# A change to a kernel

A Trainium2 kernel in raw Bass. Each change is traced through the code before it is run; then its result is given, and at the end why.

## The inputs

The reference program's inputs, by name, type and shape:

~~~text
x: float32 [8, 128, 512]
ctx_4096: float32 [8, 128, 512]
L0_attn_w_in: float32 [1284, 512]
L0_attn_conv_w: float32 [768, 4]
L0_attn_conv_b: float32 [768]
L0_attn_A_log: float32 [4]
L0_attn_D: float32 [4]
L0_attn_dt_bias: float32 [4]
L0_attn_w_out: float32 [512, 512]
L0_attn_ln1_w: float32 [512]
L0_attn_ln2_w: float32 [512]
L0_attn_gate_w: float32 [1792, 512]
L0_attn_up_w: float32 [1792, 512]
L0_attn_down_w: float32 [512, 1792]
L0_ffn_W_up: float32 [512, 512]
L0_ffn_gate_w: float32 [4, 512]
L0_ffn_expert_bias: float32 [4]
L0_ffn_lora_A: float32 [4, 8, 512]
L0_ffn_lora_B: float32 [4, 512, 8]
~~~

## The kernel

This version passes the check below. Parts that the changes do not touch are left out, as marked.

~~~python
from contextlib import ExitStack
import concourse.bass as bass
from concourse import mybir
F32 = mybir.dt.float32
F32R = mybir.dt.float32r
U8 = mybir.dt.uint8
BF16 = mybir.dt.bfloat16
ALU = mybir.AluOpType
ACT = mybir.ActivationFunctionType
AX = mybir.AxisListType
LN_EXP = "natural_log_exp_and_others"
P = 128
D = 512
DC = D // P
B = 8
L = 128
TOK = B * L
HALF = TOK // 2
HB = B // 2
H = 4
INTER = 1792
NM = INTER // P
# ... lines 23 to 26 left out
CH = 1024
# ... lines 28 to 34 left out
N_GROUP = NM
# ... lines 36 to 42 left out
WD_SET = tuple(moving for _, moving in PRODUCTS)
# ... lines 44 to 47 left out
RAW_AT = 0
SETS_AT = RAW_AT + 2 * CH
STATION_AT = SETS_AT + N_SET * 2 * CH
SIDE_AT = STATION_AT + 7 * CH
ARENA = SIDE_AT + 4 * CH
# ... lines 53 to 72 left out
def base_load(i):
    return wd_load(NM // 2) + i
def landed(n):
    return 16 * sum(raw_slot(i) == raw_slot(n) for i in range(n + 1))
def made(g, n):
    return SEQ.index((g, n)) + 1
def group_made(g):
    return max(made(g, n) for n in range(7))
def build(nc, x, ctx, ctxT, wstream, conv_w, conv_b, a_log, d_skip, dt_bias, ln1_w, ln2_w,
          gate_lora, expert_bias, lora_b, out):
    es = ExitStack()
    with es:
        def sb(name, shape, dt=F32):
            return es.enter_context(nc.sbuf_tensor(name, shape, dt))
        def sem(name):
            return es.enter_context(nc.semaphore(name))
        arena = -(-nc.sbuf_base // 32) * 32
        sb("arena", [P, 4 * ARENA], U8)
        def at(name, word, shape, dt=F32):
            return nc.alloc_sbuf_tensor_at(name, shape, dt, offset=arena + 4 * word)
        sets_t = at("sets", SETS_AT, [P, N_SET * 2 * CH], F32R)
        setsS = sets_t[:, :].rearrange("p (m s c n) -> p m s c n", m=N_SET, s=2, c=2)
        wdS = sets_t[:, :].rearrange("p (m s n) -> p m s n", m=N_SET, s=2)
        colsT = sets_t[:, B22 * 2 * CH:B22 * 2 * CH + 2 * 2 * DC * HALF] \
            .rearrange("p (b s c t) -> p b s c t", b=2, s=2, c=DC)
        sets = at("sets_f32", SETS_AT, [P, N_SET * 2 * CH])[:, :] \
            .rearrange("p (m s c n) -> p m s c n", m=N_SET, s=2, c=2)
        station_t = at("station", STATION_AT, [P, 2 * 2 * NM * P], F32R)
        groupS = station_t[:, :].rearrange("p (b s n) -> p b s n", b=2, s=2)
        hidS = groupS
        yS = station_t[:, 0:3 * CH].rearrange("p (b s n) -> p b s n", b=3, s=2)
        ringS = station_t[:, 3 * CH:7 * CH].rearrange("p (b s n) -> p b s n", b=2, s=2)
        side_t = at("side", SIDE_AT, [P, 4 * CH], F32R)
        sideS = side_t[:, :].rearrange("p (s n) -> p s n", s=2)
        side = at("side_f32", SIDE_AT, [P, 4 * CH])
        raw = at("raw", RAW_AT, [P, RAW, CH])
# ... lines 109 to 116 stand in the diff
        u2u3 = (tmp[:, 6 * D:7 * D], side[:, 4 * D:5 * D])
        u4 = (side[:, 5 * D:6 * D], side[:, 6 * D:7 * D])
        c22 = (side[:, 2 * D:3 * D], side[:, 3 * D:4 * D])
        szT = big[:, 0:4096].rearrange("p (h t) -> p h t", h=H)
        lb = big[0:3 * E * RANK, 0:D]
        cT = big[:, 4096:8192].rearrange("p (h t) -> p h t", h=H)
        xT = big[:, 8192:9216]
        bT = big[:, 9216:10240]
        dI = big[:, 10240:10752].rearrange("p (h q) -> p h q", h=H)
        dec = big[:, 10752:11776].rearrange("p (b h q) -> p b h q", b=2, h=H)
        negcs = big[0:H, 11776:12800]
        spare = big[:, 12800:13312].bitcast(BF16)
        sq_out = spare[:, 0:D]
        future = spare[:, D:2 * D].rearrange("p (h q) -> p h q", h=H)
        ln2r = big[:, 13824:14336]
        hid = big[:, :].rearrange("p (t n) -> p t n", t=B)
        hn = tmp[:, 0:1024].rearrange("p (b n) -> p b n", b=2)
        acc = tmp[:, 1024:2048].rearrange("p (b n) -> p b n", b=2)
        ln1row = acc[0:1, 0, :]
        dt_row = tmp[0:H, 2048:3072]
        sel = tmp[0:H, 3072:3584].rearrange("p (h q) -> p h q", h=H)
        u1 = tmp[:, 0:512]
        u2 = tmp[:, 512:1536].rearrange("p (b n) -> p b n", b=2)
        u3 = tmp[:, 1536:2048]
        qT = tmp[:, 2048:2560]
# ... lines 142 to 148 stand in the diff
        idle = dec[:, 0, 0:2, :].bitcast(BF16)
        xb = sb("xb", [P, 2, P + 2 * H])
        ident = sb("ident", [P, P])
        identb = sb("identb", [P, P], BF16)
        ones = sb("ones", [H, P])
        small = sb("small", [P, 23])
        epsc = small[:, 0:1]
        onec = small[:, 1:2]
        cw = sb("cw", [P, N_CONV, 4])
        cb = sb("cb", [P, N_CONV])
        dsk = small[:, 5:5 + H]
        dtb = small[0:H, 2:3]
        alog = small[0:H, 3:4]
        expa = small[0:H, 4:5]
        ga = sb("ga", [P, DC, E + E * RANK])
        zmT = sb("zmT", [3 * E * RANK, P], F32R)
        lbS = sb("lbS", [3 * E * RANK, D], F32R)
        eb = sb("eb", [P, E])
        codes = sb("codes", [P, E])
        ssq = sb("ssq", [P, 2, B])
        rst = sb("rst", [P, 2, B])
        mv = small[:, 17:23].rearrange("p (k s) -> p k s", k=3)
        lrs = small[:, 9:12]
        sm = small[:, 12:15]
        gm = small[:, 15:17]
        LN1_BANK = 7
        bank = [es.enter_context(nc.psum_tensor(f"bank{i}", [P, D], F32)) for i in range(8)]
        x_in = [sem(f"x_in{t}") for t in range(B)]
        const_in, taps_in = sem("const_in"), sem("taps_in")
        ln1_in, ln1_ps = sem("ln1_in"), sem("ln1_ps")
        raw_in = [sem(f"raw_in{i}") for i in range(RAW)]
        ctx_in = [sem(f"ctx_in{i}") for i in range(2)]
        stored = sem("stored")
        pool_setup = sem("pool_setup")
        zm_clear = sem("zm_clear")
        vec_setup = sem("vec_setup")
        idle_ok = sem("idle_ok")
        expa_ok = sem("expa_ok")
        w_hi = sem("w_hi")
        w0_hi, w0_lo, dt_lo = sem("w0_hi"), sem("w0_lo"), sem("dt_lo")
        w_lo = sem("w_lo")
        sq1, lr1, rs1, hn1 = sem("sq1"), sem("lr1"), sem("rs1"), sem("hn1")
        hT_ps, hT_hi, hT_lo = sem("hT_ps"), sem("hT_hi"), sem("hT_lo")
        ip_done, z_done = sem("ip_done"), sem("z_done")
        sp_rest, sp_sum, sp_abs, sp_relu, sp_exp, sp_ln = sem("sp_rest"), sem("sp_sum"), sem("sp_abs"), sem("sp_relu"), sem("sp_exp"), sem("sp_ln")
        dt_ok, a_ok, cs_ok = sem("dt_ok"), sem("a_ok"), sem("cs_ok")
        cv_init, cv_tap, cv_done = sem("cv_init"), sem("cv_tap"), sem("cv_done")
        s1_done, xb_ok, dec_exp = sem("s1_done"), sem("xb_ok"), sem("dec_exp")
        att_ok, attd_ok, y_ps, y_gated = sem("att_ok"), sem("attd_ok"), sem("y_ps"), sem("y_gated")
        y_hi, y_lo = sem("y_hi"), sem("y_lo")
        op_done, h_ok, hx_ok = sem("op_done"), sem("h_ok"), sem("hx_ok")
        sq2, lr2, rs2, hn2 = sem("sq2"), sem("lr2"), sem("rs2"), sem("hn2")
        h2_ps, h2_hi, h2_lo = sem("h2_ps"), sem("h2_hi"), sem("h2_lo")
        gu_done, sg_ok, hid_ok = sem("gu_done"), sem("sg_ok"), sem("hid_ok")
        h2_f32, t_lo_last = sem("h2_f32"), sem("t_lo_last")
        t_step, t_f32, t_hi, t_lo = sem("t_step"), sem("t_f32"), sem("t_hi"), sem("t_lo")
        g_sum, g_hi, g_lo = sem("g_sum"), sem("g_hi"), sem("g_lo")
        st_done, st_p1, st_u2, st_u4, st_u3 = sem("st_done"), sem("st_p1"), sem("st_u2"), sem("st_u4"), sem("st_u3")
        st_c22, st_c12, st_c21, st_c11 = sem("st_c22"), sem("st_c12"), sem("st_c21"), sem("st_c11")
        consumed = (st_p1, st_u2, st_c22, st_u3, st_c12, st_c21, st_c11)
        gate_ok, up11_ok, up_ok = sem("gate_ok"), sem("up11_ok"), sem("up_ok")
        wd_hi, wd_lo, wd_lo2 = sem("wd_hi"), sem("wd_lo"), sem("wd_lo2")
        bw_hi, bw_lo = sem("bw_hi"), sem("bw_lo")
        hid0_hi, hid0_lo = sem("hid0_hi"), sem("hid0_lo")
        lb_ok = sem("lb_ok")
        hid_hi, hid_lo, down_ps = sem("hid_hi"), sem("hid_lo"), sem("down_ps")
# ... lines 215 to 220 stand in the diff
        zmT_ps, zmT_ok, ffn_ps = sem("zmT_ps"), sem("zmT_ok"), sem("ffn_ps")
        block = es.enter_context(nc.Block())
        def tok(b):
            return bass.ts(b, L)
        def token_cols(t, part):
            return colsT[:, t // HB, part, :, bass.ts(t % HB, P)]
        def h2_sets(t):
            return slice(B12, B22 + 1) if t % 2 else slice(B11, B21 + 1)
        def h2_cols(t, part):
            return setsS[:, h2_sets(t), part, :, bass.ts(t // 2, P)]
        def h2_rows(t):
            if t < B - 2:
                first = T3 if t % 2 else T1
                return sets[:, first:first + 2, 0, :, bass.ts(2 if t < 2 else 3, P)]
            return tmp[:, bass.ds((4 + t - (B - 2)) * D, D)].rearrange("p (g c q) -> p g c q", g=2, c=2)
        def h2_bank(t):
            return 4 if t < B - 2 else t
        def h2_turned(t):
            return bank[h2_bank(t)][:, :].rearrange("p (g c q) -> p g c q", g=2, c=2)
        def classic(ab, odd, part, c):
            first = B12 if odd else B11
            return setsS[:, first + c // 2, part, c % 2, bass.ts(ab, HALF // 2)]
        def t_rows(i):
            return sets[:, T1:T4 + 1, 1, :, bass.ts(i, P)]
        def t_cols(i, part):
            return setsS[:, T1:T4 + 1, part, :, bass.ts(i, P)]
        def hid_block(m, odd):
            return hid.rearrange("p (i two) n -> p two i n", two=2)[:, odd, :, bass.ts(m, P)]
        def hid_half(m, ab):
            return hid[:, HB * ab:HB * (ab + 1), bass.ts(m, P)].rearrange("p (i two) n -> p two i n", two=2)
        def by_parity(ap):
            return ap.rearrange("p (two i n) -> p two i n", two=2, i=2)
        def product_bank(g, n):
            return bank[RING[SEQ.index((g, n)) % 8]][:, :]
        def wd(part, k):
            return wdS[:, WD_SET[k // 2], part, bass.ts(k % 2, D)]
        def half(hf):
            return bass.ts(hf, HALF)
        def blocks(ap):
# ... lines 260 to 265 stand in the diff
                sp.dma_start(raw[:, raw_slot(n), :], wstream[n]).then_inc(raw_in[raw_slot(n)], 16)
            def load_rows(t0, t1):
                for t in range(t0, t1):
                    sp.dma_start(rows[:, t, :], x[t]).then_inc(x_in[t], 16)
            load_rows(0, 1)
            sp.dma_start(ln1row, ln1_w.partition_broadcast(1)).then_inc(ln1_in, 16)
            load_rows(1, HB)
            load_chunk(0)
            load_chunk(1)
            load_rows(HB, HB + 2)
            for dst, src in ((alog[:, :], a_log), (dtb[:, :], dt_bias), (cw[:, :, :], conv_w), (cb[:, :], conv_b)):
                sp.dma_start(dst, src).then_inc(taps_in, 16)
            load_rows(HB + 2, B)
            load_chunk(2)
            for dst, src in ((dsk[:, :], d_skip.partition_broadcast(P)),
                             (ln2r, ln2_w.partition_broadcast(P)), (ga[:, :, :], gate_lora),
                             *((lb[bass.ts(i, E * RANK), :], lora_b) for i in range(3)),
                             (eb[:, :], expert_bias.partition_broadcast(P))):
                sp.dma_start(dst, src).then_inc(const_in, 16)
            load_chunk(3)
            for n in range(RAW, LOOP_CHUNK):
                sp.wait_ge(w_lo, n - RAW + 1)
                load_chunk(n)
            for g in range(G0, N_GROUP):
                n = group_load(g)
                if n < LOOP_CHUNK + 2:
                    sp.wait_ge(w_lo, n - 1)
                elif n < LOOP_CHUNK + RAW:
                    sp.wait_ge(gu_done, 4)
                    sp.wait_ge(t_f32, HB)
                else:
                    sp.wait_ge(g_sum, 4 * (g - RAW - G0 + 1))
                    sp.wait_ge(g_lo, 4 * (g - RAW - G0) + 2)
                first = LOOP_CHUNK + 3 * (g // 2 - 1) + 1
                sp.dma_start(raw[:, raw_slot(n), :].rearrange("p (a n) -> p a n", a=2),
                             wstream[first:first + 2, :, bass.ts(g % 2, D)].rearrange("a p n -> p a n")) \
# ... lines 302 to 307 left out
            for j in range(NM // 2):
# ... lines 309 to 315 left out
            for i in range(2):
                n = base_load(i)
                wait_wd_lo(sp, NM // 2 - RAW + i)
                sp.dma_start(raw[:, raw_slot(n), :], wstream[LOOP_CHUNK + 3 * (NM // 2 - 1) + 1 + i]) \
                    .then_inc(raw_in[raw_slot(n)], 16)
            for t in range(B):
                sp.wait_ge(hid_lo, t + 1)
                if t >= 2:
                    sp.wait_ge(ctx_in[t % 2], 32 * (t // 2))
                keyT, key = context(t)
                sp.dma_start(keyT, ctxT[t]).then_inc(ctx_in[t % 2], 16)
                sp.dma_start(key, ctx[t]).then_inc(ctx_in[t % 2], 16)
            sp.wait_ge(stored, 16 * B)
        @block.gpsimd
        def _(pool):
# ... lines 331 to 345 left out
            def lo_part(n, dst, hi):
                pool.wait_ge(w_hi, n + 1)
                pool.tensor_tensor(dst, raw[:, raw_slot(n), :], hi.bitcast(F32), ALU.subtract).then_inc(w_lo, 1)
            for q in range(2):
                q_ = bass.ts(q, D)
                pool.wait_ge(w0_hi, q + 1)
                pool.tensor_tensor(ringS[:, 0, 1, q_], raw[:, raw_slot(0), q_], ringS[:, 0, 0, q_].bitcast(F32),
                                   ALU.subtract).then_inc(w0_lo, 1)
# ... lines 354 to 359 left out
            for n in range(1, IN_CHUNKS):
                lo_part(n, ringS[:, n % 2, 1, :], ringS[:, n % 2, 0, :])
                if n == 2:
# ... lines 363 to 366 left out
                    pool.tensor_tensor(lbS[third, :], lb[third, :], lbS[third, :].bitcast(F32), ALU.subtract) \
# ... lines 368 to 378 left out
            def t_low(i):
                pool.wait_ge(t_hi, i + 1)
                pool.tensor_tensor(t_cols(i, 1), t_rows(i), t_cols(i, 0).bitcast(F32), ALU.subtract).then_inc(t_lo, 1)
            skip(0)
            for i in range(2):
                lo_part(OUT_CHUNK + i, sideS[:, 1, bass.ts(i, CH)], sideS[:, 0, bass.ts(i, CH)])
# ... lines 385 to 393 left out
            def weight_sums(g):
# ... lines 395 to 404 left out
                pool.tensor_tensor(s3, a11, a21, ALU.subtract).then_inc(g_sum, 1)
                pool.wait_ge(g_sum, 4 * i + 1)
                pool.tensor_tensor(s2, s1, a11, ALU.subtract).then_inc(g_sum, 1)
                pool.wait_ge(g_sum, 4 * i + 3)
                pool.tensor_tensor(s4, a12, s2, ALU.subtract).then_inc(g_sum, 1)
# ... lines 410 to 415 left out
            def wd_low(j):
                n = wd_load(j)
                pool.wait_ge(wd_hi, j + 1)
                pool.tensor_tensor(wdS[:, WD_SET[j], 1, :], raw[:, raw_slot(n), :],
                                   wdS[:, WD_SET[j], 0, :].bitcast(F32), ALU.subtract).then_inc(wd_lo2, 1)
# ... lines 421 to 444 left out
        def three_pass(pe, ps, a_hi, a_lo, b_hi, b_lo, first, last):
            pe.matmul(ps, a_hi, b_lo, start=first, stop=False)
            pe.matmul(ps, a_hi, b_hi, start=False, stop=False)
            return pe.matmul(ps, a_lo, b_hi, start=False, stop=last)
        @block.tensor
        def _(pe):
# ... lines 451 to 457 left out
            def in_proj(n, parts=1, part=0):
# ... lines 459 to 466 left out
                pe.wait_ge(hT_lo, HB * hf + (part + 1) * HB // parts)
# ... lines 468 to 477 left out
                q = bass.ts(part, width)
                for c in range(DC):
                    if m == 0:
                        for s in (1, 0):
                            mm = pe.matmul(bank[IN_BANK[n]][:, bass.ts(part, width)], w[:, 0, bass.ts(c, P)],
                                           colsT[:, hf, s, c, q], start=(c == 0 and s == 1), stop=(c == DC - 1 and s == 0))
                        continue
                    mm = three_pass(pe, bank[IN_BANK[n]][:, bass.ts(part, width)], w[:, 0, bass.ts(c, P)],
                                    w[:, 1, bass.ts(c, P)], colsT[:, hf, 0, c, q], colsT[:, hf, 1, c, q],
                                    c == 0, c == DC - 1)
                if part == parts - 1:
# ... lines 489 to 520 left out
            def out_proj(b):
# ... lines 522 to 527 left out
                for c in range(DC):
                    mm = three_pass(pe, bank[2 + b % 2][:, :],
# ... lines 530 to 540 left out
            def half_block(par, ab, g, odd):
                for c in range(DC):
                    col = g * D + c * P
                    mm = three_pass(pe, bank[4 * par + 2 * ab + g][:, bass.ts(odd, HALF // 2)],
# ... lines 545 to 553 left out
            def keep_warm(count, bk, weights, values):
                for _ in range(count):
# ... lines 556 to 606 left out
            def strassen(g, n):
# ... lines 608 to 617 left out
                for c in range(2):
                    w = bass.ds(a * HALF_K + c * P, P)
                    mm = three_pass(pe, product_bank(g, n), groupS[:, buf, 0, w], groupS[:, buf, 1, w],
# ... lines 621 to 639 left out
            def down(t, par, seg, first_use, segs=SEGS):
# ... lines 641 to 650 left out
                        pe.wait_ge(ln_u[0], t - 1)
                for k in range(k0, k1):
                    if first_tile and k % 2 == 0:
                        if k // 2 in POOL_WD:
                            pe.wait_ge(wd_lo2, POOL_WD.index(k // 2) + 1)
                        else:
                            pe.wait_ge(wd_lo, k // 2 - sum(i < k // 2 for i in POOL_WD) + 1)
                    if first_tile and k == NM - 2:
                        pe.wait_ge(hid_lo, 1)
                    mm = three_pass(pe, bank[par][:, :], hidS[:, par, 0, bass.ts(k, P)],
                                    hidS[:, par, 1, bass.ts(k, P)], wd(0, k), wd(1, k), k == 0, k == NM - 1)
                if k1 == NM:
                    mm.then_inc(down_ps, 1)
            def turn_x1(t):
                pe.wait_ge(ln_out[0], t + 1)
                for c in range(DC):
                    mm = pe.transpose(bank[2][:, bass.ts(c, P)], u1[:, bass.ts(c, P)], ident[:, :])
                mm.then_inc(q_ps, 1)
            def turn_halves(t, src, ready, banks, done):
                pe.wait_ge(ready, t + 1)
                for c in range(DC):
                    mm = pe.transpose(bank[banks[c // 2]][:, bass.ts(c % 2, P)], src[:, bass.ts(c, P)], ident[:, :])
                    if c % 2 == 1:
                        mm.then_inc(done, 1)
            def attend(t, par, halves=False):
                pe.wait_ge(q_ok, t + 1)
                pe.wait_ge(ctx_in[par], 16 * (t + 2 - par))
                keyT, _ = context(t)
                for c in range(DC):
                    if halves and c == 2:
                        pe.wait_ge(q_ok, t + 2)
                    mm = pe.matmul(bank[4][:, 0:P], qT[:, bass.ts(c, P)], blocks(keyT)[:, c, :],
                                   start=(c == 0), stop=(c == DC - 1))
                mm.then_inc(sc_ps, 1)
            def turn_ex(t):
# ... lines 686 to 694 stand in the diff
                    mm = pe.transpose(bank[3][:, bass.ts(c, P)], u2[:, par, bass.ts(c, P)], ident[:, :])
                mm.then_inc(x2_ps, 1)
            def route(t, bk=7, halves=False):
                pe.wait_ge(x2_ok, t + 2 if halves else t + 1)
                for c in range(DC):
                    mm = pe.matmul(bank[bk][:, 0:E + E * RANK], x2T[:, bass.ts(c, P)], ga[:, c, :],
                                   start=(c == 0), stop=(c == DC - 1))
                mm.then_inc(route_ps, 1)
            def base(t, first_use=False, bk=6, halves=False):
                pe.wait_ge(x2_lo, t + 1)
                if first_use:
                    pe.wait_ge(bw_lo, 2)
                elif bk == 6:
                    pe.wait_ge(ln_u[2], t)
                for c in range(DC):
                    if halves and c == 2:
                        pe.wait_ge(x2_lo, t + 2)
                    q, k = bass.ts(c, P), bass.ts(c, D)
                    three_pass(pe, bank[bk][:, :], x2S[:, 0, q], x2S[:, 1, q], sideS[:, 0, k], sideS[:, 1, k],
                               c == 0, False)
            def turn_z(t):
                pe.wait_ge(zm_ok, t + 1)
                pe.transpose(bank[7][:, P:2 * P], zm, ident[:, :]).then_inc(zmT_ps, 1)
            def lora(t, bk=6):
                pe.wait_ge(zmT_ok, t + 1)
                pe.matmul(bank[bk][:, :], zmT[:, :], lbS[:, :], start=False, stop=True).then_inc(ffn_ps, 1)
            def tail(t, par, d=True, a=True, f=True, first_d=False, first_f=False):
                if d:
                    down(t, par, 0, first_d)
                if a:
                    turn_x1(t - 1)
                if f:
                    turn_x2(t - 2, par)
                if d:
                    down(t, par, 1, first_d)
# ... lines 730 to 784 left out
        def _(act):
            def hi_part(n, dst):
                act.wait_ge(raw_in[raw_slot(n)], landed(n))
                act.activation(dst, raw[:, raw_slot(n), :], ACT.Copy).then_inc(w_hi, 1)
# ... lines 789 to 811 left out
            def hi_of_hT(t):
                act.wait_ge(hT_ps, t + 1)
                act.activation(token_cols(t, 0), blocks(bank[t % 2][:, :]), ACT.Copy).then_inc(hT_hi, 1)
            def softplus_rest(hf):
                n = IN_ORDER.index((0, hf))
                act.wait_ge(ip_done, n + 1)
                act.activation(dt_row[:, half(hf)], bank[IN_BANK[n]][DT_LO:DT_LO + H, :], ACT.Copy).then_inc(sp_rest, 1)
# ... lines 819 to 842 left out
            def decay(b):
# ... lines 844 to 846 left out
                act.activation(xb[:, b % 2, :], bank[5][:, 0:P + 2 * H], ACT.Copy).then_inc(xb_ok, 1)
# ... lines 848 to 851 left out
            def hi_of_y(b):
                act.wait_ge(y_gated, b + 1)
                act.activation(yS[:, b % 3, 0, :], hn[:, b % 2, :], ACT.Copy).then_inc(y_hi, 1)
# ... lines 855 to 858 left out
            def hi_of_h2(b):
# ... lines 860 to 864 left out
                act.activation(h2_cols(b, 0), h2_turned(b), ACT.Copy).then_inc(h2_hi, 1)
            def f32_of_h2(b):
# ... lines 867 to 869 left out
                act.activation(h2_rows(b), h2_turned(b), ACT.Copy).then_inc(h2_f32, 1)
            def hi_of_t(i):
# ... lines 872 to 874 left out
                act.activation(t_cols(i, 0), t_rows(i), ACT.Copy).then_inc(t_hi, 1)
            act.preload_act_table_set(LN_EXP)
            def first_hi(q):
                q_ = bass.ts(q, D)
                act.wait_ge(raw_in[raw_slot(0)], 16)
                act.activation(ringS[:, 0, 0, q_], raw[:, raw_slot(0), q_], ACT.Copy).then_inc(w0_hi, 1)
# ... lines 881 to 922 left out
            act.preload_act_table_set(LN_EXP)
            decay(0)
            for i in range(2):
                hi_part(OUT_CHUNK + i, sideS[:, 0, bass.ts(i, CH)])
# ... lines 927 to 932 left out
            act.preload_act_table_set(LN_EXP)
# ... lines 934 to 960 left out
            def weight_hi(g):
# ... lines 962 to 969 left out
                act.activation(groupS[:, buf, 0, 0:D], raw[:, raw_slot(n), 0:D], ACT.Copy).then_inc(g_hi, 1)
                act.activation(groupS[:, buf, 0, D:D + HALF_K], raw[:, raw_slot(n), D + HALF_K:2 * D], ACT.Copy) \
                    .then_inc(g_hi, 1)
            def sums_hi(g):
                i, buf = g - G0, g % 2
                act.wait_ge(g_sum, 4 * (i + 1))
                act.activation(groupS[:, buf, 0, D + HALF_K:7 * HALF_K], sums, ACT.Copy).then_inc(g_hi, 1)
            def copy_p1(g):
# ... lines 978 to 983 left out
                act.activation(part1[buf], product_bank(g, P1), ACT.Copy).then_inc(st_p1, 1)
# ... lines 985 to 994 left out
            def wd_high(j):
                n = wd_load(j)
                act.wait_ge(raw_in[raw_slot(n)], landed(n))
                act.wait_ge(st_done, made(LAST_UP, j))
                act.activation(wdS[:, WD_SET[j], 0, :], raw[:, raw_slot(n), :], ACT.Copy).then_inc(wd_hi, 1)
            def bw_high(i):
                n = base_load(i)
                act.wait_ge(raw_in[raw_slot(n)], landed(n))
                act.activation(sideS[:, 0, bass.ts(i, CH)], raw[:, raw_slot(n), :], ACT.Copy).then_inc(bw_hi, 1)
            sg_classic(0, 0, 0)
            weight_hi(G0)
            sg_classic(1, 1, 0)
            sums_hi(G0)
            sg_classic(2, 0, 1)
            sg_classic(3, 1, 1)
            for g in range(G0, LAST_GATE):
                weight_hi(g + 1)
                copy_p1(g)
                sums_hi(g + 1)
                if g % 2 == 0:
                    gate_silu(g, 3, st_c22, c22[0])
                    gate_silu(g, 1, st_c12, u4[0])
                    gate_silu(g, 2, st_c21, u2u3[0])
                    gate_silu(g, 0, st_c11, part1[0])
            weight_hi(LAST_UP)
            copy_p1(LAST_GATE)
            sums_hi(LAST_UP)
            copy_p1(LAST_UP)
            wd_high(0)
            gate_silu(LAST_GATE, 3, st_c22, c22[0])
            wd_high(1)
            gate_silu(LAST_GATE, 1, st_c12, u4[0])
            wd_high(2)
            gate_silu(LAST_GATE, 2, st_c21, u2u3[0])
            act.wait_ge(st_done, group_made(LAST_GATE))
            act.wait_ge(up_ok, 3 * (NM // 2 - 2))
# ... lines 1031 to 1036 stand in the diff
            act.wait_ge(up11_ok, NM // 2 - 1)
            act.activation(hidS[:, 0, 0, (NM - 2) * P:NM * P], big[:, (NM - 2) * P:NM * P], ACT.Copy).then_inc(hid_hi, 1)
            wd_high(NM // 2 - 1)
            def split_hid(t, par, first_use=False):
                if not first_use:
                    act.wait_ge(down_ps, t - 1)
                act.activation(hidS[:, par, 0, :], big[:, bass.ds(t * (NM * P), NM * P)], ACT.Copy) \
                    .then_inc(hid_hi, 1)
            def rstd(i, t, slot=None):
                k = i if slot is None else slot
                act.wait_ge(ln_mv[i], t + 1)
                act.activation(lrs[:, k:k + 1], mv[:, k, 1:2], ACT.Ln, bias=epsc[:, :]).then_inc(ln_log[i], 1)
                act.wait_ge(ln_log[i], t + 1)
                act.activation(lrs[:, k:k + 1], lrs[:, k:k + 1], ACT.Exp, scale=-0.5).then_inc(ln_rs[i], 1)
            def store(t, u=u3):
                act.wait_ge(ln_out[2], t + 1)
                act.dma_start(out[bass.ds(t, 1)].rearrange("a p n -> (a p) n"), u).then_inc(stored, 16)
            def copy_q(t):
                act.wait_ge(q_ps, t + 1)
                act.activation(qT, bank[2][:, :], ACT.Copy).then_inc(q_ok, 1)
            def copy_x2(t):
                act.wait_ge(x2_ps, t + 1)
                act.activation(x2T, bank[3][:, :], ACT.Copy).then_inc(x2_ok, 1)
            def copy_halves(t, dst, ready, banks, done):
                for i in range(2):
                    act.wait_ge(ready, t + 1 + i)
                    act.activation(dst[:, bass.ts(i, 2 * P)], bank[banks[i]][:, 0:2 * P], ACT.Copy).then_inc(done, 1)
            def exp_scores(t):
                act.wait_ge(mx_ok, t + 1)
# ... lines 1066 to 1072 stand in the diff
            def tail(t, par, a=True, f=True, g=True, split=True, first_split=False):
                if a:
                    rstd(0, t - 1)
                if g:
                    rstd(2, t - 3)
                if split:
# ... lines 1079 to 1084 stand in the diff
                    store(t - 3)
                if a:
                    exp_scores(t - 1)
                if f:
# ... lines 1089 to 1095 stand in the diff
            bw_high(1)
            tail(1, 1, f=False, g=False)
            tail(2, 0, g=False)
            with act.Fori(1, B // 2 - 1) as j:
                tail(2 * j + 1, 1)
                tail(2 * j + 2, 0)
            last = B - 1
# ... lines 1103 to 1112 stand in the diff
            copy_z(last - 2)
            exp_scores(last)
            rstd(1, last)
            copy_halves(last, x2T, x2_ps, (3, 5), x2_ok)
            copy_z(last - 1)
            rstd(2, last - 2)
            store(last - 2)
            copy_z(last)
            rstd(2, last - 1)
            rstd(2, last, slot=0)
            store(last - 1, u1)
            store(last, u_last)
        @block.vector
        def _(v):
            v.memset(epsc[:, :], EPS)
            v.memset(idle, 0.0).then_inc(idle_ok, 1)
            v.memset(ones[:, :], 1.0)
            v.memset(onec[:, :], 1.0).then_inc(vec_setup, 1)
            def norm1(t):
                v.wait_ge(rs1, t + 1)
                if t >= 2:
                    v.wait_ge(hT_ps, t - 1)
                v.scalar_tensor_tensor(out=hn[:, t % 2, :], in0=rows[:, t, :], scalar=rst[:, 0, t:t + 1],
                                       in1=bank[LN1_BANK][:, :], op0=ALU.mult, op1=ALU.mult).then_inc(hn1, 1)
            def low(t, src, hi_ready, done):
                v.wait_ge(hi_ready, t + 1)
                v.tensor_tensor(token_cols(t, 1), blocks(src), token_cols(t, 0).bitcast(F32),
                                ALU.subtract).then_inc(done, 1)
            def low1(t):
                low(t, bank[t % 2][:, :], hT_hi, hT_lo)
            v.wait_ge(ln1_ps, 1)
            norm1(0)
            norm1(1)
            norm1(2)
            low1(0)
            norm1(3)
# ... lines 1149 to 1219 left out
            def low_y(b):
                v.wait_ge(y_hi, b + 1)
                v.tensor_tensor(yS[:, b % 3, 1, :], hn[:, b % 2, :], yS[:, b % 3, 0, :].bitcast(F32), ALU.subtract) \
                    .then_inc(y_lo, 1)
            def low_h2(b):
                v.wait_ge(h2_hi, b + 1)
                v.tensor_tensor(h2_cols(b, 1), h2_turned(b), h2_cols(b, 0).bitcast(F32), ALU.subtract).then_inc(h2_lo, 1)
            def token_sums(i):
# ... lines 1228 to 1230 left out
                v.tensor_tensor(f[:, 0, :, :], b12, b11, ALU.subtract).then_inc(t_step, 1)
                v.tensor_tensor(f[:, 2, :, :], b22, b12, ALU.subtract)
                v.wait_ge(t_step, 2 * i + 1)
                v.tensor_tensor(f[:, 1, :, :], b22, f[:, 0, :, :], ALU.subtract).then_inc(t_step, 1)
                v.wait_ge(t_step, 2 * i + 2)
                v.tensor_tensor(f[:, 3, :, :], f[:, 1, :, :], b21, ALU.subtract).then_inc(t_f32, 1)
# ... lines 1237 to 1271 left out
            def weight_lo(g):
                i, n, buf = g - G0, group_load(g), g % 2
                for k, (lo, hi) in enumerate(((0, D), (D, D + HALF_K))):
                    src = raw[:, raw_slot(n), 0:D] if k == 0 else raw[:, raw_slot(n), D + HALF_K:2 * D]
                    v.wait_ge(g_hi, 3 * i + k + 1)
                    v.tensor_tensor(groupS[:, buf, 1, lo:hi], src, groupS[:, buf, 0, lo:hi].bitcast(F32), ALU.subtract) \
                        .then_inc(g_lo, 1)
            def sums_lo(g, k):
                i, buf = g - G0, g % 2
                q = bass.ds(D + HALF_K + k * D, D)
# ... lines 1282 to 1284 left out
                v.tensor_tensor(groupS[:, buf, 1, q], sums[:, bass.ts(k, D)], groupS[:, buf, 0, q].bitcast(F32),
                                ALU.subtract).then_inc(g_lo, 1)
# ... lines 1287 to 1293 left out
            def wd_low(j):
                n = wd_load(j)
                v.wait_ge(wd_hi, j + 1)
                v.tensor_tensor(wdS[:, WD_SET[j], 1, :], raw[:, raw_slot(n), :],
                                wdS[:, WD_SET[j], 0, :].bitcast(F32), ALU.subtract).then_inc(wd_lo, 1)
            def bw_low(i):
                n = base_load(i)
                v.wait_ge(bw_hi, i + 1)
                v.tensor_tensor(sideS[:, 1, bass.ts(i, CH)], raw[:, raw_slot(n), :],
                                sideS[:, 0, bass.ts(i, CH)].bitcast(F32), ALU.subtract).then_inc(bw_lo, 1)
            hidden(0, 0, 0, 0)
            v.wait_ge(t_hi, HB)
            v.tensor_tensor(t_cols(HB - 1, 1), t_rows(HB - 1), t_cols(HB - 1, 0).bitcast(F32), ALU.subtract) \
# ... lines 1307 to 1334 left out
            def make_c21(g):
                combine(g, P4, u2u3[g % 2], u2u3[g % 2], st_c21, ALU.subtract)
# ... lines 1337 to 1363 left out
            v.tensor_tensor(hidS[:, 0, 1, 0:(NM - 2) * P], big[:, 0:(NM - 2) * P],
                            hidS[:, 0, 0, 0:(NM - 2) * P].bitcast(F32), ALU.subtract).then_inc(hid0_lo, 1)
# ... lines 1366 to 1370 left out
            v.tensor_tensor(hid_block(NM - 1, 0), blocks(sg[:, 2, :]), blocks(u2u3[1]), ALU.mult)
# ... lines 1372 to 1374 left out
            v.tensor_tensor(hidS[:, 0, 1, (NM - 2) * P:NM * P], big[:, (NM - 2) * P:NM * P],
                            hidS[:, 0, 0, (NM - 2) * P:NM * P].bitcast(F32), ALU.subtract).then_inc(hid_lo, 1)
            wd_low(5)
            wd_low(6)
            def split_hid(t, par):
                v.wait_ge(hid_hi, t + 1)
                v.tensor_tensor(hidS[:, par, 1, :], big[:, bass.ds(t * (NM * P), NM * P)],
                                hidS[:, par, 0, :].bitcast(F32), ALU.subtract).then_inc(hid_lo, 1)
# ... lines 1383 to 1388 left out
            def normed(i, t, u, slot=None):
                k = i if slot is None else slot
                v.wait_ge(ln_rs[i], t + 1)
                v.tensor_scalar(u, u, mv[:, k, 0:1], lrs[:, k:k + 1], ALU.subtract, ALU.mult).then_inc(ln_out[i], 1)
            def route(t, bk=7):
# ... lines 1394 to 1402 left out
                v.wait_ge(lg_step, 5 * t + 4)
                v.tensor_scalar(lg[:, 2, :], lg[:, 1, :], gm[:, 1:2], None, ALU.is_equal).then_inc(lg_step, 1)
                v.wait_ge(lg_step, 5 * t + 5)
                er = E * RANK
                z = zm[:, 3 * er:4 * er]
                v.tensor_tensor(z.rearrange("p (e r) -> p e r", e=E),
                                bank[bk][:, E:E + er].rearrange("p (e r) -> p e r", e=E),
                                lg[:, 2, :].unsqueeze(2).broadcast_to([P, E, RANK]), ALU.mult).then_inc(z_step, 1)
                v.wait_ge(z_step, 2 * t + 1)
                v.tensor_copy(zm[:, 0:4 * er].rearrange("p (a b r) -> p a b r", a=2, b=2)[:, :, 0, :].bitcast(F32R),
                              z.unsqueeze(1).broadcast_to([P, 2, er])).then_inc(z_step, 1)
                v.wait_ge(z_step, 2 * t + 2)
                v.tensor_tensor(zm[:, er:2 * er].bitcast(F32R), z, zm[:, 0:er], ALU.subtract).then_inc(zm_ok, 1)
            def add_mlp(t, par):
                v.wait_ge(down_ps, t + 1)
                v.tensor_tensor(u1, bank[par][:, :], rows[:, bass.ds(t, 1), :].rearrange("p a n -> p (a n)"),
                                ALU.add).then_inc(ln_u[0], 1)
            def add_ffn(t, par, u=u3, bk=6, stored_tiles=None):
                v.wait_ge(ffn_ps, t + 1)
                if stored_tiles is not None:
                    v.wait_ge(stored, 16 * stored_tiles)
                v.tensor_tensor(u, bank[bk][:, :], u2[:, par, :], ALU.add).then_inc(ln_u[2], 1)
            def split_x2(t):
                v.wait_ge(x2_ok, t + 1)
                v.tensor_copy(x2S[:, 0, :], x2T).then_inc(x2_hi, 1)
                v.wait_ge(x2_hi, t + 1)
                v.tensor_tensor(x2S[:, 1, :], x2T, x2S[:, 0, :].bitcast(F32), ALU.subtract).then_inc(x2_lo, 1)
            def split_halves(t):
                for i in range(2):
                    src = x2T[:, bass.ts(i, 2 * P)]
                    v.wait_ge(x2_ok, t + 1 + i)
                    v.tensor_copy(x2S[:, 0, bass.ts(i, 2 * P)], src).then_inc(x2_hi, 1)
                    v.wait_ge(x2_hi, t + 1 + i)
                    v.tensor_tensor(x2S[:, 1, bass.ts(i, 2 * P)], src, x2S[:, 0, bass.ts(i, 2 * P)].bitcast(F32),
                                    ALU.subtract).then_inc(x2_lo, 1)
# ... lines 1438 to 1443 stand in the diff
                v.wait_ge(rinv_ok, t + 1)
                v.wait_ge(pv_ps, t + 1)
                v.scalar_tensor_tensor(out=u2[:, par, :], in0=bank[5][:, :], scalar=sm[:, 2:3], in1=u1,
                                       op0=ALU.mult, op1=ALU.add).then_inc(ln_u[1], 1)
            def tail(t, par, a=True, f=True, g=True, split=True, first_g=False):
                if a:
                    add_mlp(t - 1, 1 - par)
                    moments(0, t - 1, u1)
                if g:
                    add_ffn(t - 3, 1 - par, stored_tiles=None if first_g else t - 3)
                    moments(2, t - 3, u3)
                if a:
                    normed(0, t - 1, u1)
                if g:
                    normed(2, t - 3, u3)
                if f:
# ... lines 1460 to 1467 stand in the diff
                    add_attention(t - 1, 1 - par)
                    moments(1, t - 1, u2[:, 1 - par, :])
                    normed(1, t - 1, u2[:, 1 - par, :])
            v.wait_ge(zm_clear, 1)
            tail(0, 0, a=False, f=False, g=False)
            bw_low(0)
            bw_low(1)
            tail(1, 1, f=False, g=False)
            tail(2, 0, g=False)
            tail(3, 1, first_g=True)
            tail(4, 0)
            with v.Fori(2, B // 2 - 1) as j:
                tail(2 * j + 1, 1)
                tail(2 * j + 2, 0)
            last = B - 1
            add_mlp(last - 1, 0)
            moments(0, last - 1, u1)
            add_ffn(last - 3, 0, stored_tiles=last - 3)
            moments(2, last - 3, u3)
            normed(0, last - 1, u1)
# ... lines 1488 to 1494 stand in the diff
            moments(0, last, u1)
            normed(0, last, u1)
# ... lines 1497 to 1502 stand in the diff
            moments(1, last, u2[:, 1, :])
            normed(1, last, u2[:, 1, :])
            route(last - 1)
            split_halves(last)
            normed(2, last - 2, u3)
            route(last, bk=1)
            add_ffn(last - 1, 0, u=u1)
            moments(2, last - 1, u1)
            add_ffn(last, 1, u=u_last, bk=0)
            moments(2, last, u_last, slot=0)
            normed(2, last - 1, u1)
            normed(2, last, u_last, slot=0)
def kernel(**inputs):
    import numpy as np
    from concourse import bacc
    from concourse.bass_utils import run_bass_kernel_spmd
    get = {k.replace("L0_", ""): np.asarray(v) for k, v in inputs.items()}
    def stationary(wT):
        return wT.reshape(DC, P, -1, P).transpose(2, 1, 0, 3).reshape(-1, P, D)
    w_inT = get["attn_w_in"].T
    inner = H * P
    dt_block = np.zeros((D, P), w_inT.dtype)
    dt_block[:, 0:H] = w_inT[:, 2 * inner + 2 * P:]
    in_blocks = stationary(np.concatenate([dt_block, w_inT[:, inner:2 * inner + 2 * P], w_inT[:, 0:inner],
                                           np.zeros((D, P), w_inT.dtype)], axis=1))
    gate, up = (stationary(get[k].T) for k in ("attn_gate_w", "attn_up_w"))
    def pairs(blocks):
        return blocks.reshape(-1, 2, P, D).transpose(0, 2, 1, 3).reshape(-1, P, CH)
    w_in = pairs(in_blocks)
    w_gu = np.concatenate([gate, up], axis=2)
    w_out, w_down, w_base = (pairs(get[k].T.reshape(-1, P, D)) for k in ("attn_w_out", "attn_down_w", "ffn_W_up"))
    ring = np.concatenate([w_gu, w_base])
    loop = [c for j in range(NM // 2) for c in (w_down[j], ring[2 * j + 2], ring[2 * j + 3])]
    wstream = np.concatenate([w_in, w_out, ring[0:2], np.stack(loop)])
    gate_lora = np.concatenate([get["ffn_gate_w"], get["ffn_lora_A"].reshape(E * RANK, D)]).T
# ... lines 1538 to 1558 left out
~~~

## The check

Each version is built for the chip and then run in the instruction-level simulator with its race detector on. The run must end, and the outputs must be finite and agree with the reference within bounds. A version can fail by a data race, a semaphore race, a deadlock, NaN or inf, wrong values, a read of memory that it has not written, or a refusal by the build. The simulator fills memory that was never written with NaN and refuses most reads of bytes that still belong to an earlier tile.

## Change 1, to the kernel above

~~~diff
--- before.py
+++ after.py
@@ -109,8 +109,13 @@
         rawS = at("rawS", RAW_AT, [P, RAW * CH], F32R)
         x2S = rawS[:, CH:2 * CH].rearrange("p (s n) -> p s n", s=2)
         rows = sb("rows", [P, B, D])
+        big_at = -(-nc.sbuf_base // 32) * 32
         big = sb("big", [P, NM * TOK])
+        keyS = nc.alloc_sbuf_tensor_at("keyS", [P, NM * TOK], F32R, offset=big_at)
+        tmp_at = -(-nc.sbuf_base // 32) * 32
         tmp = sb("tmp", [P, 7 * D])
+        exS = (nc.alloc_sbuf_tensor_at("ex_hi", [P, P], F32R, offset=tmp_at + 4 * 3200),
+               at("ex_lo", RAW_AT + 2 * CH, [P, P], F32R))
         sums = side[:, 0:CH]
         sg = tmp[:, 0:4 * D].rearrange("p (k n) -> p k n", k=4)
         part1 = (tmp[:, 4 * D:5 * D], tmp[:, 5 * D:6 * D])
@@ -142,7 +147,6 @@
         u_last = qT
         x2T = tmp[:, 2560:3072]
         ex = tmp[:, 3072:3200]
-        exT = tmp[:, 3200:3328]
         zm = tmp[:, 3328:3456]
         stats = tmp[:, 3456:3474].rearrange("p (k s) -> p k s", k=3)
         lg = tmp[:, 3488:3488 + 3 * E].rearrange("p (k e) -> p k e", k=3)
@@ -215,6 +219,7 @@
         ln_u, ln_st, ln_mv, ln_log, ln_rs, ln_out = (
             [sem(f"ln{i}_{what}") for i in (1, 2, 3)] for what in ("u", "st", "mv", "log", "rs", "out"))
         q_ps, q_ok, sc_ps, mx_ok, ex_ok = sem("q_ps"), sem("q_ok"), sem("sc_ps"), sem("mx_ok"), sem("ex_ok")
+        exT_lo, key_hi, key_lo = sem("exT_lo"), sem("key_hi"), sem("key_lo")
         rinv_ok, exT_ps, exT_ok, pv_ps = sem("rinv_ok"), sem("exT_ps"), sem("exT_ok"), sem("pv_ps")
         x2_ps, x2_ok, x2_hi, x2_lo = sem("x2_ps"), sem("x2_ok"), sem("x2_hi"), sem("x2_lo")
         route_ps, lg_step, z_step, zm_ok = sem("route_ps"), sem("lg_step"), sem("z_step"), sem("zm_ok")
@@ -260,6 +265,8 @@
             return ap.rearrange("p (c q) -> p c q", c=DC)
         def context(t):
             return (big[:, bass.ds(t * (NM * P), D)], big[:, bass.ds(t * (NM * P) + D, D)])
+        def key_part(t, part):
+            return keyS[:, bass.ds(t * (NM * P) + (1 if part else 2) * D, D)]
         @block.sync
         def _(sp):
             def load_chunk(n):
@@ -686,9 +693,10 @@
                 pe.wait_ge(ex_ok, t + 1)
                 pe.transpose(bank[4][:, P:2 * P], ex, ident[:, :]).then_inc(exT_ps, 1)
             def mix(t):
-                pe.wait_ge(exT_ok, t + 1)
-                _, key = context(t)
-                pe.matmul(bank[5][:, :], exT, key, start=True, stop=True).then_inc(pv_ps, 1)
+                pe.wait_ge(exT_lo, t + 1)
+                pe.wait_ge(key_lo, t + 1)
+                three_pass(pe, bank[5][:, :], exS[0][:, :], exS[1][:, :], key_part(t, 0), key_part(t, 1),
+                           True, True).then_inc(pv_ps, 1)
             def turn_x2(t, par):
                 pe.wait_ge(ln_out[1], t + 1)
                 for c in range(DC):
@@ -1031,6 +1039,7 @@
             act.wait_ge(up11_ok, NM // 2 - 2)
             act.activation(hidS[:, 0, 0, 0:(NM - 2) * P], big[:, 0:(NM - 2) * P], ACT.Copy).then_inc(hid0_hi, 1)
             gate_silu(LAST_GATE, 0, st_c11, part1[0])
+            act.preload_act_table_set(LN_EXP)
             wd_high(3)
             wd_high(4)
             wd_high(5)
@@ -1066,7 +1075,10 @@
                 act.activation(ex, bank[4][:, 0:P], ACT.Exp, bias=sm[:, 0:1], accum_out=sm[:, 1:2]) \
                     .then_inc(ex_ok, 1)
                 act.wait_ge(exT_ps, t + 1)
-                act.activation(exT, bank[4][:, P:2 * P], ACT.Copy).then_inc(exT_ok, 1)
+                act.activation(exS[0][:, :], bank[4][:, P:2 * P], ACT.Copy).then_inc(exT_ok, 1)
+            def key_high(t, par):
+                act.wait_ge(ctx_in[par], 16 * (t + 2 - par))
+                act.activation(key_part(t, 0), context(t)[1], ACT.Copy).then_inc(key_hi, 1)
             def copy_z(t):
                 act.wait_ge(zmT_ps, t + 1)
                 act.activation(zmT[:, :], bank[7][0:3 * E * RANK, P:2 * P], ACT.Copy).then_inc(zmT_ok, 1)
@@ -1079,6 +1091,7 @@
                     split_hid(t + 1, 1 - par, first_split)
                 if a:
                     copy_q(t - 1)
+                    key_high(t - 1, 1 - par)
                 if f:
                     copy_x2(t - 2)
                 if g:
@@ -1089,7 +1102,6 @@
                     copy_z(t - 2)
                 if a:
                     rstd(1, t - 1)
-            act.preload_act_table_set(LN_EXP)
             act.wait_ge(up_ok, 3 * (NM // 2 - 1) - 1)
             tail(0, 0, a=False, f=False, g=False, first_split=True)
             bw_high(0)
@@ -1103,10 +1115,12 @@
             rstd(0, last - 1)
             rstd(2, last - 3)
             copy_q(last - 1)
+            key_high(last - 1, 0)
             copy_x2(last - 2)
             store(last - 3)
             exp_scores(last - 1)
             rstd(1, last - 1)
+            key_high(last, 1)
             rstd(0, last)
             copy_x2(last - 1)
             copy_halves(last, qT, q_ps, (2, 0), q_ok)
@@ -1438,6 +1452,14 @@
             def row_max(t):
                 v.wait_ge(sc_ps, t + 1)
                 v.tensor_reduce(sm[:, 0:1], bank[4][:, 0:P], AX.X, ALU.max, negate=True).then_inc(mx_ok, 1)
+            def key_low(t):
+                hi, lo = key_part(t, 0), key_part(t, 1)
+                v.wait_ge(key_hi, t + 1)
+                v.tensor_tensor(lo, context(t)[1], hi.bitcast(F32), ALU.subtract).then_inc(key_lo, 1)
+            def ex_low(t):
+                v.wait_ge(exT_ok, t + 1)
+                v.tensor_tensor(exS[1][:, :], bank[4][:, P:2 * P], exS[0][:, :].bitcast(F32), ALU.subtract) \
+                    .then_inc(exT_lo, 1)
             def add_attention(t, par):
                 v.wait_ge(ex_ok, t + 1)
                 v.reciprocal(sm[:, 2:3], sm[:, 1:2]).then_inc(rinv_ok, 1)
@@ -1460,8 +1482,11 @@
                     split_x2(t - 2)
                 if a:
                     row_max(t - 1)
+                    key_low(t - 1)
                 if split:
                     split_hid(t + 1, 1 - par)
+                if a:
+                    ex_low(t - 1)
                 if f:
                     route(t - 2)
                 if a:
@@ -1488,7 +1513,10 @@
             normed(2, last - 3, u3)
             split_x2(last - 2)
             row_max(last - 1)
+            key_low(last - 1)
+            ex_low(last - 1)
             add_attention(last - 1, 0)
+            key_low(last)
             moments(1, last - 1, u2[:, 0, :])
             normed(1, last - 1, u2[:, 0, :])
             add_mlp(last, 1)
@@ -1497,6 +1525,7 @@
             route(last - 2)
             row_max(last)
             split_x2(last - 1)
+            ex_low(last)
             add_ffn(last - 2, 1, stored_tiles=last - 2)
             moments(2, last - 2, u3)
             add_attention(last, 1)
~~~

### Trace

**Step 1. The hunks, in order.**
- Lines 109-116: `big_at`, `keyS` (F32R view of `big`), `tmp_at`, `exS` = (`ex_hi` at `tmp` word 3200, `ex_lo` at arena word `RAW_AT + 2 * CH`).
- Line 142: plain `exT` removed.
- Semaphores: `exT_lo`, `key_hi`, `key_lo` added.
- `key_part(t, part)`: part 0 at `t*1792 + 1024`, part 1 at `t*1792 + 512`, each 512 words.
- PE `mix`: waits `exT_lo` and `key_lo`, then `three_pass` into bank 5.
- ACT: `preload_act_table_set(LN_EXP)` moved up beside `wd_high(3)`.
- ACT: `exp_scores` writes `exS[0]`; `key_high` added.
- ACT `tail`: `key_high(t - 1, 1 - par)` after `copy_q`. Epilogue: `key_high(last - 1, 0)` and `key_high(last, 1)`.
- Vector: `key_low` and `ex_low` defined, then placed in `tail` and in the epilogue.

**Step 2. Do the new views sit where they are meant to?** `rows` takes 8·512·4 = 16384 bytes, and `big` 14336·4 = 57344 bytes, both multiples of 32, so rounding `sbuf_base` up matches the idiom used for `arena`. `ex_hi` covers `tmp` words 3200 to 3327, exactly the old `exT`; `zm` starts at 3328. `keyS` covers `big` and adds no space.

**Step 3. Is `ex_lo` free memory?** It begins at arena word 2048, which is the start of `sets` and also of raw slot 2 if `RAW` is 4, as the four unconditional `load_chunk` calls suggest. The values of `RAW`, the set indices and `WD_SET` are left out. The printed waits fit: loads below `LOOP_CHUNK + 2` need only `w_lo`, while the next ones wait for `gu_done` and `t_f32`, as they would if slots 2 and 3 covered a set that only the classic blocks use. On that layout no `wd` operand would be lost. The point stays inferred, since the constants are not printed.

**Step 4. Does the key split overwrite live data?** `context(t)[1]` is words `t*1792+512` to `+1023`. Part 1 is the same range, so `key_low` computes `lo = key - hi` in place, element for element. Part 0 lies at +1024 to +1535, in the old hidden rows of tile `t`. SP issues the context loads after `sp.wait_ge(hid_lo, t + 1)`, and `key_high` waits `ctx_in[par]`. For t=0 that is 32, for t=1 it is 32, for t=6 it is 128, for t=7 it is 128: two full DMAs per tile of that parity. `hid_lo` follows the hi copy through `hid_hi`, so both readers of the hidden row have finished. `attend` reads only `keyT`, at +0 to +511. This closes.

**Step 5. Are the new operands legal and written before use?** `key_high` and the `exS[0]` copy are ScalarE copies into F32R SBUF views. `ex_low` reads one PSUM tensor, bank 4, and one SBUF tensor; the Trainium skill's PSUM page allows at most one PSUM tensor input for VectorE. All starts are at partition 0. `mix` waits `exT_lo` and `key_lo`, which come after `exT_ok` and `key_hi`, so all four operands exist.

**Step 6. Bank 4 and buffer reuse.** `ex_low(t)` waits `exT_ok`, so ACT's read of bank 4 has completed. PE cannot pass `mix(t)` before `exT_lo`, so a later `attend` after that `mix` is ordered after the vector read. `add_attention(t)` waits `pv_ps`, so the next `ex_low` overwrites `ex_lo` only after `mix(t)`. `exS[0]` is rewritten only after a later `turn_ex`, behind that `mix` in the PE order if the left-out `tail` lines keep tiles in order.

**Step 7. Do the ordinary tails progress?** Take `tail(1, 1)`. ACT reaches `copy_q(0)`, then `key_high(0, 0)`, which needs only context 0. Vector does `row_max(0)` (PE needs `q_ok` 1, already given), `key_low(0)` (key_hi 1), the split of tile 2, then `ex_low(0)`. ACT's `exp_scores(0)` needs `mx_ok`, raised by the earlier `row_max(0)`. In `tail(4, 0)`, `key_high(3, 1)` and `key_low(3)` meet at `key_hi` 4; the store of tile 1 before it needs `normed(2, 1)`, which is earlier on Vector. One point cannot be settled: `ex_low(t - 1)` now stands before `route(t - 2)`, so PE must issue `turn_ex` before `turn_z`; PE's lines 730 to 784 are left out. Apart from that, no cycle is visible in these tails.

**Step 8. Counts at the epilogue.** ACT's tails with `a` are t=1, 2, then j=1 and 2 giving 3, 4, 5, 6. Thus `key_high` has run for tiles 0 to 5, and `key_hi` is 6. Vector likewise has run `moments(1, ...)` for tiles 0 to 5. `last` is 7.

**Step 9. Do the two epilogues interlock?** ACT's order from the diff is `copy_q(6)`, `key_high(6, 0)` (key_hi 7), `copy_x2(5)`, `store(4)`, `exp_scores(6)`, `rstd(1, 6)`, then the new `key_high(7, 1)`. Vector's order is `row_max(6)`, `key_low(6)` (needs 7, met), `ex_low(6)`, `add_attention(6, 0)`, then the new `key_low(7)`, and only after it `moments(1, 6, u2[:, 0, :])`.

Vector at `key_low(7)` executes `v.wait_ge(key_hi, 8)`. The eighth increment is made by `key_high(7, 1)`. ACT must first get through `rstd(1, 6)`, whose first line is `act.wait_ge(ln_mv[1], 7)`.

**Step 10. Can anything else raise `ln_mv[1]` to 7?** The body of `moments` is left out, but `rstd` for LayerNorm 2 of tile 6 consumes the statistics of `u2[:, 0, :]`, and the only printed call producing them is `moments(1, last - 1, u2[:, 0, :])` on Vector. Six earlier calls serve the waits 1 to 6 of `rstd(1, 0)` to `rstd(1, 5)`. The seventh stands behind the blocked `key_low(7)`. The Trainium skill's architecture page gives each engine its own instruction stream, and its PSUM page calls the ScalarE and VectorE queues strict FIFO, so neither engine can reach past its wait. The cycle is Vector `key_low(7)` → ACT `key_high(7)` → ACT `rstd(1, 6)` → Vector `moments(1, 6)` → Vector `key_low(7)`.

**Step 11. Remaining places.** The moved table preload precedes the first `Ln` and `Exp` of the tails, with only copies printed between. `ex_low(7)` after `split_x2(6)` sits beyond the stuck point and adds nothing earlier.

**Step 12. Weighing.** The layout and the steady tails show no race in the printed lines; the `route` ordering of step 7 is open and would also be a stall. The epilogue cycle of steps 9 and 10 holds on every schedule, whatever the timing of DMA or PE. The forecast is a deadlock, with ACT stopped at `ln_mv[1]` ≥ 7 and Vector at `key_hi` ≥ 8.

Verdict before the run: it deadlocks (chance of passing: 3 in 100).

### Result

The version deadlocked.

~~~text
DeadlockException: Deadlock detected!
simulate(): machine quiescent with 47 timeline(s) still parked — deadlock:
  core 0 I-2502: parked on SemWait { wait: SyncWait { sync_type: semaphore, id: 220, ant_name: Some("ln2_out"), wait_mode: sem_ge_imm, wait_value: Some(7), wait_reg: None }, receive_overhead_ns: 29 }
  core 0 I-3319: parked on SemWait { wait: SyncWait { sync_type: semaphore, id: 211, ant_name: Some("ln2_mv"), wait_mode: sem_ge_imm, wait_value: Some(7), wait_reg: None }, receive_overhead_ns: 8 }
[cut]
~~~

## Trying a fix

Steps 9 and 10 already found this fault. The wait on `ln2_mv` for 7 is `rstd(1, last - 1)`; the one on `ln2_out` for 7 is `turn_x2` of tile 6. Vector's wait is in the cut part. `key_low(last)` must follow `moments(1, last - 1, ...)`, which feeds `rstd` ahead of `key_high(last, 1)`.

~~~diff
--- before.py
+++ after.py
@@ -1517,7 +1517,7 @@
             ex_low(last - 1)
             add_attention(last - 1, 0)
-            key_low(last)
             moments(1, last - 1, u2[:, 0, :])
             normed(1, last - 1, u2[:, 0, :])
+            key_low(last)
             add_mlp(last, 1)
             moments(0, last, u1)
~~~

Vector now raises `ln_mv[1]` to 7 before it waits on `key_hi` for 8. ACT passes `rstd(1, last - 1)`, which serves `normed`, and then runs `key_high(last, 1)`. `mix(last)` still waits on `key_lo` for 8, so no count changes. The remaining risk is `ex_low(last)` before `add_ffn(last - 2, ...)`: left-out PE lines could issue the base product of tile 6, which waits for that add, before `turn_ex(last)`. That would be a second deadlock, but it is less likely than a pass. Chance of passing: 82 in 100.

The patched version passed the check.

The run confirms that the cycle is gone and that the epilogue order in the forecast's risk causes no stall; the patched version was not run on a chip. The patch cures the fault. It moves one line, adds no wait and keeps the whole change, but `key_low(last)` no longer runs before `moments(1, last - 1, ...)`. Moving `key_high(last, 1)` ahead of ACT's `rstd(1, last - 1)` would also break the cycle by the printed lines; no run tested that.

## Why change 1 failed

The rule that decides is the code's cycle of waits, with each engine's program order: a wait cannot be met by work that stands, directly or through another engine, behind it. Before the change `mix` read the key straight from `context(t)`, so Vector had no key wait ahead of `moments(1, last - 1, ...)`. A chip would hang as well (not run): the Trainium skill's page on hangs names unsatisfiable waits as a cause.

The trace in hindsight. Steps 8 to 10 hold and decided it.

Step 7 is false in "the store of tile 1 before it": in ACT's `tail`, `key_high(t - 1, 1 - par)` comes before `store(t - 3)`, so in `tail(4, 0)` the store of tile 1 follows `key_high(3, 1)`. The outcome does not depend on this.

Step 7's open doubt, `ex_low(t - 1)` before `route(t - 2)`, is also in the patched version, which ran to the end, so it is no deadlock there. Step 3 guessed `RAW` and the set layout, and step 6 assumed left-out PE order; the patched version keeps both and the simulator found no fault.

To carry over. When a producer and its waiting consumer are added to the unrolled epilogues of two in-order engines, list what each engine must get past before its new line, and check that the producer's earlier waits are not met by work behind the consumer's wait.
